# A change to a kernel

A Trainium2 kernel in raw Bass. Each change is traced through the code before it is run; then its result is given, and at the end why.

## The inputs

The reference program's inputs, by name, type and shape:

~~~text
L0_attn_x: float32 [2, 1024, 256]
L0_attn_W_K: float32 [16, 128, 256]
L0_attn_W_Q: float32 [16, 128, 256]
L0_attn_W_V: float32 [16, 128, 256]
L0_attn_W_O: float32 [256, 2048]
L0_ffn_router_weight: float32 [32, 256]
L0_ffn_e_score_correction_bias: float32 [32]
L0_ffn_gate_proj: float32 [32, 128, 256]
L0_ffn_up_proj: float32 [32, 128, 256]
L0_ffn_down_proj: float32 [32, 256, 128]
L0_ffn_shared_gate: float32 [256, 256]
L0_ffn_shared_up: float32 [256, 256]
L0_ffn_shared_down: float32 [256, 256]
~~~

## The kernel

This version passes the check below. Parts that the changes do not touch are left out, as marked.

~~~python
import concourse.bass as bass
import numpy as np
from concourse import mybir
from contextlib import ExitStack
F32 = mybir.dt.float32
F32R = mybir.dt.float32r
BF16 = mybir.dt.bfloat16
ALU = mybir.AluOpType
ACT = mybir.ActivationFunctionType
AX = mybir.AxisListType
P = 128
B, S, D = 2, 1024, 256
H, DH = 16, 128
E, I, SI = 32, 128, 256
G, TOPG, TOPK = 8, 4, 8
SCALE = 2.5
EPS = 1e-5
MASKED = -1.0e30
NEVER = -3.0e38
ND = D // P
NT = S // P
NQ = 512
NC = S // NQ
BC = NQ // P
PAIRS = H // 2
EX = E + SI // I
PAIR = """
# ... lines 28 to 32 left out
START = """
# ... lines 34 to 36 left out
MIDDLE = """
# ... lines 38 to 43 left out
ROUTE = """
# ... lines 45 to 50 left out
LAST = """
# ... lines 52 to 56 left out
def items(order):
    return [(w[0], *(int(i) for i in w[1:].split(".")), *([0] * ("." not in w))) for w in order.split()]
PROJ = [(1, "q", 0), (1, "k", 0), (1, "q", 1), (1, "k", 1),
        (0, "q", 0), (0, "k", 0), (0, "q", 1), (0, "k", 1)] + [(None, "v", n) for n in range(NT // 2)]
NX = len(PROJ)
X_OWN = 4
ROWS = 2 * NT
TRS = 2 * (BC + NT)
BANKED = TRS + 2 * 2 * NC
NP = B * PAIRS
STATS, APPLY = 2 * BC + 1, BC + 4
TILES = 96
PT = TILES // 2
WORD = 16
BIG = 16384.0
GU = 2 * ND * I
RING, WC = 8, 2 * GU
PRE, WITH_PRE = 6, 5
PRE_LAST = EX - PRE * WITH_PRE
NEWTON = range(NC, B * NC + 2)
NS = B * NT
NTASK = NS + B * PT
LEAD, DEALT_BEHIND = 4, (26, 34, 42, 50)
NSH = SI // I
TAIL = 36
COMBINE = NT + PT + 6
LAST_ROUTED = NT + B * PT - 1
BY_DVE = 5
BY_PE = NT - BY_DVE
ADDS = NT * TOPK + BY_DVE * TOPK
YQ, XQ, GATHERS = 4, 4, 60
SCATTER_FROM, GATHER_FROM = 15, 15 + NT * TOPK // 2
def dealt():
    shared = [("s", 0, i) for i in range(NT)]
    result = shared[:LEAD]
    del shared[:LEAD]
    for u in range(B * PT):
        result.append(("m", *divmod(u, PT)))
        if u in DEALT_BEHIND:
            result.append(shared.pop(0))
    return result + shared + [("s", 1, i) for i in range(NT)]
TASKS = dealt()
def is_rows(g):
    return g < NTASK and TASKS[g][0] == "m"
def routed_at(u):
    return TASKS.index(("m", *divmod(u, PT)))
def step_items(n):
    result = [("A", n + 2, 0)] * (n + 2 < NTASK) + [("E", n + 4, 0)] * is_rows(n + 4)
    return result + [("B", n + 1, 0)] * (n + 1 < NTASK) + [("C", n, 0)]
# ... lines 106 to 119 left out
def tail_items():
    result, late = [], [("F", 1, k * NT + t) for k in range(TOPK) for t in range(BY_DVE)]
    for n in range(TAIL, NTASK):
        if n >= LAST_ROUTED:
            result += late[:BY_DVE]
            del late[:BY_DVE]
        result += step_items(n)
        if n >= COMBINE and 2 * (n - COMBINE) < NT * TOPK:
            result += [("F", 0, 2 * (n - COMBINE)), ("F", 0, 2 * (n - COMBINE) + 1)]
        if n > LAST_ROUTED:
            result += [("D", t, n - LAST_ROUTED - 1) for t in range(BY_DVE, NT)]
    return result + late + [("S", t, 0) for t in range(BY_DVE, NT)]
def woven(order, extra):
    result = list(order)
    for n, item in reversed(list(enumerate(extra))):
        result.insert((n + 1) * len(order) // (len(extra) + 1), item)
    return result
START, PAIR, MIDDLE = items(START), items(PAIR), items(MIDDLE)
ROUTE, LAST = items(ROUTE), items(LAST) + after_attention()
SLOTS = woven(PAIR, [("G", 0, n) for n in range(10)] + [("K", 0, 0), ("Q", 0, 0)])
DISPATCH = woven(PAIR, [("K", 0, n) for n in range(1, 7)] + [("J", 0, 0), ("Z", 0, 0)]
                 + [("K", 0, n) for n in range(7, 19)])
def flat(t):
    return t[:, :, :].rearrange("p a b -> p (a b)")
def walk(order):
    count = {"TW": 0, "V": 0, "XYLMQJZ": 0}
    for kind, k, n in order:
        group = next((g for g in count if kind in g), None)
        yield kind, k, n, count.get(group)
        if group:
            count[group] += 1
def count_of(order, what):
    return next(m for *item, m in walk(order) if tuple(item) == what)
def t_count(k, n):
    return [0, BC, BC + NT, 2 * BC + NT][k] + n
def uses(order):
    return sum(kind in "XYLMQJZ" for kind, _, _ in order)
def runs():
    result, x_before = [], uses(START)
    for first, end, order in [(0, PAIRS - 1, PAIR), (PAIRS - 1, PAIRS, MIDDLE), (PAIRS, PAIRS + 1, ROUTE),
                              (PAIRS + 1, PAIRS + 2, SLOTS), (PAIRS + 2, PAIRS + 3, DISPATCH),
                              (PAIRS + 3, NP - 1, PAIR),
                              (NP - 1, NP, LAST)]:
        result.append((first, end, order, x_before))
        x_before += (end - first) * uses(order)
    return result
RUNS = runs()
X_ROUTE, X_SLOTS, X_DISPATCH, X_LAST = RUNS[2][3], RUNS[3][3], RUNS[4][3], RUNS[-1][3]
def each_pair(engine, pair, unroll_from=NP, loop_to=NP):
    for first, end, order, x_before in RUNS:
        b = first // PAIRS
        if end - first == 1 or first >= unroll_from:
            for p in range(first, end):
                pair(b, p, order, (p - first) * NX + x_before)
        else:
            with engine.Fori(first, min(end, loop_to) if first < loop_to else end) as p:
                pair(b, p, order, (p - first) * NX + x_before)
            for p in range(loop_to, end) if first < loop_to else ():
                pair(b, p, order, (p - first) * NX + x_before)
def pow_count(q):
    return sum(5 if n in NEWTON else 1 for n in range(q))
def apply_count(q):
    return sum(BC if n in NEWTON else APPLY for n in range(q))
def norm_of(order, half):
    return half + B * NC if order in (ROUTE, LAST) else half
def gathered(i):
    return i % NT, i // NT
def scored(k):
    return ((k + 1) // 2) % 2, (k + 1) % 2, k == 3
def width(r):
    return P * (r + 1)
def layer(nc, x, w_a, w_b, w_o, router, bias, experts, out):
    with ExitStack() as ctx:
        build(nc, ctx, x, w_a, w_b, w_o, router, bias, experts, out)
def build(nc, ctx, x, w_a, w_b, w_o, router, bias, experts, out):
    def sb(name, shape, dt=F32, until=ctx):
        return until.enter_context(nc.sbuf_tensor(name, shape, dt))
    def sem(name):
        return ctx.enter_context(nc.semaphore("s_" + name))
    ws = nc.dram_tensor("ws", [EX, P, 2 * GU], F32, kind="Internal").ap()
    xs = [nc.dram_tensor(f"xs_{b}", [TILES * P, D], F32, kind="Internal").ap() for b in range(B)]
# ... lines 201 to 205 left out
    zero, neg_half = sb("zero", [P, 1]), sb("neg_half", [P, 1])
# ... lines 207 to 217 left out
    score, biased = sb("score", [P, NT, E]), sb("biased", [P, NT, E])
    pair_a, pair_b, group = sb("pair_a", [P, NT, G]), sb("pair_b", [P, NT, G]), sb("group", [P, NT, G])
    rank, kept = sb("rank", [P, NT, G]), sb("kept", [P, NT, G])
    best, taken = sb("best", [P, NT, 8]), sb("taken", [P, NT, E])
    total, inv_total = sb("total", [P, NT]), sb("inv_total", [P, NT])
    coeff = sb("coeff", [P, NT, E])
    below, thr = sb("below", [P, E, E], BF16), sb("thr", [P, NT])
    tri, ones = sb("tri", [P, P], BF16), sb("ones", [P, P], BF16)
    chosen, seen = sb("chosen", [P, NT, E], BF16), sb("seen", [P, NT + 1, E], BF16)
    slots = [sb(f"slots{b}", [P, NT, TOPK], mybir.dt.int32) for b in range(B)]
    ck = [sb(f"ck{b}", [P, NT, TOPK]) for b in range(B)]
    tiles, base, end = sb("tiles", [P, E]), sb("base", [P, E]), sb("end", [P, E])
    number_int = sb("number_int", [1, TILES], mybir.dt.int32)[:, :]
    number, owner = sb("number", [1, TILES]), sb("owner", [1, TILES])
    need = [sb(f"need{b}", [1, TOPK], mybir.dt.int32) for b in range(B)]
    owners = [sb(f"owners{b}", [1, TILES // WORD], mybir.dt.int32) for b in range(B)]
    bit, gain = sb("bit", [1, TILES]), sb("gain", [1, TILES])
    bits = sb("bits", [1, TILES // WORD])
    ends = [sb(f"ends{b}", [1, E], mybir.dt.int32) for b in range(B)]
    expT_b1, counts_b1 = raw_a[0:E, :], raw_b[:, 0:(NT + 1) * E]
    with ExitStack() as attention:
        prob = [sb(f"prob{c}", [P, BC, NQ * (c + 1)], F32, attention) for c in range(NC)]
        pT_hi = [sb(f"pT_hi{n}", [P, NQ], F32R, attention) for n in range(3)]
        pT_lo = [sb(f"pT_lo{n}", [P, NQ], F32R, attention) for n in range(3)]
        split_to = [sb(f"split_to{n}", [P, 2 * GU + 2 * D], F32R, attention) for n in range(2)]
        raw = [sb(f"raw{n}", [P, GU + D], F32, attention) for n in range(2)]
        v_hi = [sb(f"v_hi{a}", [P, NT, DH], F32R, attention) for a in range(2)]
        v_lo = [sb(f"v_lo{a}", [P, NT, DH], F32R, attention) for a in range(2)]
        v_raw = sb("v_raw", [P, NT, DH], F32, attention)
        q_hi = [sb(f"q_hi{a}", [P, S], F32R, attention) for a in range(2)]
        q_lo = [sb(f"q_lo{a}", [P, S], F32R, attention) for a in range(2)]
        k_hi = [sb(f"k_hi{a}", [P, S], F32R, attention) for a in range(2)]
        k_lo = [sb(f"k_lo{a}", [P, S], F32R, attention) for a in range(2)]
        b_hi, b_lo = [sb(w, [P, 512], F32R, attention) for w in ("b_hi", "b_lo")]
        raw_o = sb("raw_o", [P, 2, D], F32, attention)
        o_hi = [sb(f"o_hi{a}", [P, D], F32R, attention) for a in range(2)]
        o_lo = [sb(f"o_lo{a}", [P, D], F32R, attention) for a in range(2)]
        pL_hi, pL_lo = [sb(w, [P, 2 * P], F32R, attention) for w in ("pL_hi", "pL_lo")]
        z_hi, z_lo = [sb(w, [P, NQ], F32R, attention) for w in ("z_hi", "z_lo")]
    with ExitStack() as routing:
        sb("below_split", [P, 6 * S + 6 * NQ], F32, routing)
        room_b0 = [sb(f"room{n}", [P, S], F32, routing) for n in range(3)]
        counts_b0 = sb("counts", [P, (NT + 1) * E], F32, routing)
        expT_b0 = sb("expT", [E, S], F32, routing)
    ring_cols = sb("ring", [P, RING * WC], F32R)
    above_ring = sb("above_ring", [P, 4 * D])
    shared_gu = [sb(f"shared_gu{n}", [P, 2 * GU], F32R)[:, :] for n in range(NSH)]
# ... lines 265 to 290 left out
    ps_s = [ctx.enter_context(nc.psum_tensor(f"ps_s{n}", [P, S], F32)) for n in range(2)]
    ps_t = [ctx.enter_context(nc.psum_tensor(f"ps_t{n}", [P, NQ], F32)) for n in range(2)]
    ps_z = ctx.enter_context(nc.psum_tensor("ps_z", [P, NQ], F32))
    ps_x = ctx.enter_context(nc.psum_tensor("ps_x", [P, NQ], F32))
# ... lines 295 to 299 left out
    s_const, s_load = sem("const"), [sem(f"load{n}") for n in range(B * NT // 2)]
# ... lines 301 to 304 left out
    s_a, s_b, s_v1 = sem("split_a"), sem("split_b"), sem("split_v1")
    s_o = [sem(f"split_o{a}") for a in range(2)]
    s_pool = sem("pool_hi")
    s_scores, s_max, s_exp = sem("scores"), sem("max"), sem("exp")
    s_bank, s_hi, s_bank_free = sem("bank"), sem("pT_hi"), sem("bank_free")
    s_pv = sem("pv")
# ... lines 311 to 321 left out
    s_y, s_y_out, s_y_add = sem("y"), sem("y_out"), sem("y_add")
    s_y_shared, s_shared = sem("y_shared"), sem("shared")
    s_ys = [sem(f"ys{n}") for n in range(YQ)]
    s_yg, s_acc = [sem(f"yg{n}") for n in range(GATHERS)], sem("acc")
    s_diagonal, s_sum = sem("diagonal"), sem("sum")
    s_need = sem("need")
    s_out = [sem(f"out{b}") for b in range(B)]
    EXP0, BANK0, PV0, X0, O0 = 2, 2, 3, 1, 1
    WS0, YS0 = 16, 16
    CONSTS = 25 + WORD
    X_SCORES = [X0 + x_before + count_of(order, ("M", b, 0)) + 1
                for b, (order, x_before) in enumerate([(ROUTE, X_ROUTE), (LAST, X_LAST)])]
    X_RANKS = [X0 + x_before + count_of(order, ("Q", b, 0)) + 1
               for b, (order, x_before) in enumerate([(SLOTS, X_SLOTS), (LAST, X_LAST)])]
    X_NEED = [X0 + x_before + count_of(order, ("Z", b, 0)) + 1
              for b, (order, x_before) in enumerate([(DISPATCH, X_DISPATCH), (LAST, X_LAST)])]
    X_TOKENS = X0 + X_LAST + count_of(LAST, ("Y", 2 * NC - 1, ND - 1)) + 1
    def done(g):
        what, b, i = TASKS[g]
        return (s_y, 2 * (b * PT + i) + 2) if what == "m" else (s_y_shared, b * NT + i + 1)
    def y_done(b, t):
        return b * TILES + t
    block = ctx.enter_context(nc.Block())
    @block.sync
    def _(sp):
# ... lines 347 to 353 left out
        for n in range(2):
            sp.dma_start(raw[n][:, 0:GU], experts[n][:, 0:GU]).then_inc(s_raw[n], 16)
            sp.sem_inc(s_ws[n], WS0)
        sp.wait_ge(s_const, CONSTS)
        def store_split(e, p, k, last):
            sp.wait_ge(s_pre, p * PRE + k + 1)
            sp.dma_start(ws[e], split_to[k % 2][:, 0:2 * GU].bitcast(F32)).then_inc(s_ws[k % 2], 16)
            if not last:
                sp.dma_start(raw[k % 2][:, 0:GU], experts[e + 2][:, 0:GU]).then_inc(s_raw[k % 2], 16)
        def pair(p, now, then, count, fill):
            sp.wait_ge(s_a, 2 * (p + 1))
            if then is not None:
# ... lines 366 to 392 left out
        def relay(b, place):
            sp.wait_ge(s_ring[place % RING if b == 0 else (-1 - place) % RING],
                       32 * (place // RING + (1 if b == 0 else E // RING)))
            sp.sem_inc(s_w, 1)
        def load(slot, which):
            sp.dma_start(ring[slot].bitcast(F32), ws[which]).then_inc(s_ring[slot], 16)
            sp.dma_start(ring_down[slot], experts[which][:, GU:]).then_inc(s_ring[slot], 16)
        def until_done(b, e):
            until = sp.value_load(ends[b][0:1, e:e + 1], min_val=0, max_val=TILES)
            sp.wait_ge(s_y, until + y_done(b, 0))
        sp.wait_ge(s_tables, 1)
        for n in range(NSH):
            sp.dma_start(shared_gu[n].bitcast(F32), ws[E + n]).then_inc(s_shared, 16)
            sp.dma_start(shared_down[n], experts[E + n][:, GU:]).then_inc(s_shared, 16)
        sp.wait_ge(s_pv, PV0 + NP * TRS)
        for e in range(E):
            if e >= RING:
# ... lines 410 to 433 left out
    def _(pool):
        pool.memset(ident[:, :], 0.0).then_inc(s_const, 1)
        pool.memset(neg_half[:, :], -0.5).then_inc(s_const, 1)
        pool.memset(zero[:, :], 0.0).then_inc(s_const, 1)
        pool.memset(ident_bf[:, :], 0.0).then_inc(s_const, 1)
        pool.memset(causal[:, :], 0.0).then_inc(s_const, 1)
# ... lines 440 to 446 left out
        for signal in s_ys:
            pool.sem_inc(signal, YS0)
        def split(hi, lo, src, count, done):
            pool.tensor_tensor(hi, src, zero[:, 0:1].to_broadcast([P, src.shape[-1]]),
                               ALU.add).then_inc(s_pool, 1)
            pool.wait_ge(s_pool, count + 1)
            pool.tensor_tensor(lo, src, hi.bitcast(F32), ALU.subtract).then_inc(done, 1)
        def power(q):
            pool.wait_ge(s_stats, (q + 1) * STATS)
            k, own = q % 2, pow_count(q)
            pool.tensor_tensor(inv[:, k, :], var[:, k, :],
                               neg_half[:, 0:1].to_broadcast([P, BC]), ALU.pow).then_inc(s_pow, 1)
            if q not in NEWTON:
                return
            pool.wait_ge(s_apply, apply_count(q - 1))
            pool.wait_ge(s_pow, own + 1)
            pool.tensor_tensor(tmp[:, k, :], inv[:, k, :], inv[:, k, :], ALU.mult).then_inc(s_pow, 1)
            pool.wait_ge(s_pow, own + 2)
            pool.tensor_tensor(tmp2[:, k, :], tmp[:, k, :], var[:, k, :], ALU.mult).then_inc(s_pow, 1)
            pool.wait_ge(s_pow, own + 3)
            pool.tensor_scalar(tmp[:, k, :], tmp2[:, k, :], -0.5, 1.5, ALU.mult, ALU.add).then_inc(s_pow, 1)
            pool.wait_ge(s_pow, own + 4)
            pool.tensor_tensor(scale[:, k, :], inv[:, k, :], tmp[:, k, :], ALU.mult).then_inc(s_pow, 1)
        def split_a(count):
            for part in range(2):
                at = slice(part * 512, (part + 1) * 512)
                split(a_hi[:, at], a_lo[:, at], raw_a[:, at], count + part, s_a)
        power(0)
        power(1)
        pool.wait_ge(s_apply, APPLY - BC)
        pool.wait_ge(s_raw_a, 16)
        split_a(0)
        pool.wait_ge(s_raw_b, 16)
        split(b_hi[:, :], b_lo[:, :], raw_b[:, :], 2, s_b)
        pool.wait_ge(s_raw_o[0], 16)
        split(o_hi[0][:, :], o_lo[0][:, :], raw_o[:, 0, :], 3, s_o[0])
        pool.wait_ge(s_in, 32)
        split(flat(rw_hi), flat(rw_lo), flat(rw), 4, s_router)
        pool.memset(pL_hi[:, 0:P].bitcast(F32), 0.0).then_inc(s_const, 1)
        pool.memset(pL_lo[:, 0:P].bitcast(F32), 0.0).then_inc(s_const, 1)
        pool.memset(flat(taken), 0.0).then_inc(s_const, 1)
        pool.memset(ones[:, :], 1.0).then_inc(s_const, 1)
        pool.memset(seen[:, 0, :], 0.0).then_inc(s_const, 1)
        pool.memset(tri[:, :], 1.0).then_inc(s_const, 1)
        pool.memset(below[:, :, :], 1.0).then_inc(s_const, 1)
        pool.memset(earlier[:, :, :], 1.0).then_inc(s_const, 1)
        pool.memset(gain[:, :], 0.0).then_inc(s_const, 1)
        for i in range(WORD):
            pool.memset(bit[:, :].rearrange("p (w i) -> p w i", i=WORD)[:, :, i],
                        float(2 ** (4 + i)) if i else 0.0).then_inc(s_const, 1)
        pool.iota(number_int, pattern=[[1, TILES]], base=0, channel_multiplier=0).then_inc(s_const, 1)
        pool.iota(thr_int, pattern=[[P, NT]], base=0, channel_multiplier=0).then_inc(s_const, 1)
        pool.wait_ge(s_const, 18 + 1 + WORD)
        pool.tensor_copy(number[:, :], number_int).then_inc(s_const, 1)
        pool.tensor_copy(thr[:, 1:], thr_int[:, 1:]).then_inc(s_const, 1)
        pool.memset(thr[:, 0:1], -1.0).then_inc(s_const, 1)
        pool.affine_select(out=tri[:, :], in_=tri[:, :], compare_op=ALU.is_gt, fill=0.0,
                           base=0, pattern=[[1, P]], channel_multiplier=-1).then_inc(s_const, 1)
        pool.affine_select(out=below[:, :, :], in_=below[:, :, :], compare_op=ALU.is_gt, fill=0.0,
                           base=0, pattern=[[1, E], [-1, E]], channel_multiplier=0).then_inc(s_const, 1)
        pool.affine_select(out=earlier[:, :, :], in_=earlier[:, :, :], compare_op=ALU.is_gt, fill=0.0,
                           base=0, pattern=[[1, G], [-1, G]], channel_multiplier=0).then_inc(s_const, 1)
        def split_v1(p, count, x_before):
            pool.wait_ge(s_x_free, x_before + X0)
            pool.wait_ge(s_pv, PV0 + p * TRS)
            split(flat(v_hi[1]), flat(v_lo[1]), flat(v_raw), count, s_v1)
        def split_o1(p, count):
            pool.wait_ge(s_raw_o[1], 16 * p + 16)
            pool.wait_ge(s_bank, p * BANKED + 1)
            split(o_hi[1][:, :], o_lo[1][:, :], raw_o[:, 1, :], count, s_o[1])
        def pre_split(p, k, count):
            pool.wait_ge(s_raw[k % 2], 16 * (PRE // 2 * p + k // 2) + 16)
            pool.wait_ge(s_ws[k % 2], 16 * (PRE // 2 * p + k // 2) + WS0)
            split(split_to[k % 2][:, 0:GU], split_to[k % 2][:, GU:2 * GU], raw[k % 2][:, 0:GU], count, s_pre)
        def scatter(b, i):
            t, k = divmod(i, TOPK)
            pool.indirect_dma_start(
                xs[b], bass.IndirectOffsetOnAxis(ap=slots[b][:, t, k:k + 1], axis=0),
                xn[:, t, :], None).then_inc(s_xs[b], 16)
        def paced_scatters(p, values, done):
            for n, v in enumerate(values):
                pool.wait_ge(s_pv, PV0 + p * TRS + v)
                scatter(0, (p - PAIRS - 3) * 16 + done + n)
        def pair(b, p, order, x_before):
            early = b == 0
            looped = not isinstance(p, int)
            own = PRE if looped and early else PRE_LAST * (not looped and p == WITH_PRE)
            n = (6 + PRE) * p + 5 if own else 6 * p + 5 + EX
            if order is not LAST:
                pool.wait_ge(s_raw_a, 16 * p + 32)
                pool.wait_ge(s_x, x_before)
                split_a(n)
                n += 2
                if order is MIDDLE:
                    power(2)
                    power(3)
                elif order is ROUTE:
                    power(4)
                    power(5)
                if own:
                    pre_split(p, 0, n)
                    n += 1
            split_v1(p, n, x_before)
            split_o1(p, n + 1)
            n += 2
            for k in range(1, min(own, 3)):
                pre_split(p, k, n)
                n += 1
            if order is LAST:
                return
            dispatching = not early and p >= PAIRS + 3
            if dispatching:
                if p == PAIRS + 3:
                    pool.wait_ge(s_slots, 1)
# ... lines 561 to 567 left out
            pool.wait_ge(s_raw_o[0], 16 * p + 32)
            pool.wait_ge(s_pv, PV0 + p * TRS + t_count(2, 0) + 1)
            split(o_hi[0][:, :], o_lo[0][:, :], raw_o[:, 0, :], n + 1, s_o[0])
            n += 2
# ... lines 572 to 579 left out
        def behind_task(g):
            pool.wait_ge(*done(g))
        def gather(b, i):
            t, k = gathered(i)
            n = (b * NT * TOPK + i) % GATHERS
            pool.indirect_dma_start(
                yg[n], None, xs[b],
                bass.IndirectOffsetOnAxis(ap=slots[b][:, t, k:k + 1], axis=0)).then_inc(s_yg[n], 16)
# ... lines 588 to 608 left out
    def _(pe):
        pe.sem_inc(s_pv, PV0)
        pe.wait_ge(s_const, 8)
        def three(to, w_hi, w_lo, m_hi, m_lo, start, stop, joins=False):
            pe.matmul(to, w_hi, m_hi, start=start, stop=False, skip_group_check=joins)
            pe.matmul(to, w_hi, m_lo, start=False, stop=False, skip_group_check=joins)
            return pe.matmul(to, w_lo, m_hi, start=False, stop=stop, skip_group_check=joins)
        def transpose_xn(q, d, bank):
            for t in range(BC):
                pe.wait_ge(s_apply, apply_count(q + 1) - BC + t + 1)
                last = pe.transpose(bank[:, t * P:(t + 1) * P],
                                    xn[:, q % NC * BC + t, d * P:(d + 1) * P], ident[:, :])
            last.then_inc(s_x, 1)
# ... lines 622 to 658 left out
        def transpose(c, n, bank, use, rows):
            pe.wait_ge(s_bank_free, use + BANK0 - 1)
            pe.wait_ge(s_exp, rows + EXP0)
            for j in range(max(n - c * BC, 0), BC):
                last = pe.transpose(bank[:, j * P:(j + 1) * P], prob[c][:, j, n * P:(n + 1) * P],
                                    ident[:, :])
            last.then_inc(s_bank, 1)
        def times_v(a, c, n, t, t_use):
            pe.wait_ge(s_bank_free, t_use + BANK0 + 1)
            diag = max(n - c * BC, 0)
            if diag == BC - 1:
                m_hi, m_lo, q0 = pL_hi[:, :], pL_lo[:, :], (BC - 2) * P
            else:
                q0 = diag * P
                m_hi, m_lo = pT_hi[t % 3][:, q0:], pT_lo[t % 3][:, q0:]
            three(ps_z[:, q0:], v_hi[a][:, n, :], v_lo[a][:, n, :], m_hi, m_lo, n == 0,
                  n == (c + 1) * BC - 1).then_inc(s_pv, 1)
        def project_out(a, n, bank, use, chunk, weights):
            pe.wait_ge(s_bank_free, use + BANK0 - 1)
            pe.wait_ge(s_z_lo, chunk)
            pe.wait_ge(s_o[a], weights)
            for j in range(2):
                q = slice((2 * n + j) * P, (2 * n + j + 1) * P)
                last = three(bank[:, j * D:(j + 1) * D], z_hi[:, q], z_lo[:, q],
                             o_hi[a][:, :], o_lo[a][:, :], True, True)
            last.then_inc(s_bank, 1)
        def attend(kind, k, n, m, p, order, x_before):
# ... lines 686 to 694 left out
            elif kind == "V":
                if a == 1 and n == 0:
                    pe.wait_ge(s_v1, p + 1)
                times_v(a, c, n, m, p * BANKED + count_of(order, ("T", k, n)))
            elif kind == "W":
                project_out(a, n, ps_t[m % 2], p * BANKED + m, p * 4 + k + 1,
                            p + 1 if a == 0 else p + 1 + O0)
        def logits(b, c, to):
            at = slice(b * S + c * NQ, b * S + (c + 1) * NQ)
            for d in range(ND):
                last = three(to[0:E, :], rw_hi[:, d, :], rw_lo[:, d, :], xT_hi[:, d, at],
                             xT_lo[:, d, at], d == 0, d == ND - 1)
            last.then_inc(s_x, 1)
        def transpose_scores(to, b):
            for t in range(NT):
                last = pe.transpose(to[:, t * E:(t + 1) * E], expT[b][:, t * P:(t + 1) * P],
                                    ident[0:E, 0:E])
            last.then_inc(s_x, 1)
        def count_ranks(b):
            pe.wait_ge(s_seen, b + 1)
            pe.matmul(ps_x[:, 0:NT * E], ones[:, :], seen[:, 0:NT, :].rearrange("p t e -> p (t e)"),
                      start=True, stop=False)
            pe.matmul(ps_x[:, 0:NT * E], tri[:, :], flat(chosen), start=False, stop=True)
            pe.matmul(ps_x[:, NT * E:(NT + 1) * E], ones[:, :], seen[:, NT, :],
                      start=True, stop=True).then_inc(s_x, 1)
        def turn(to, t, rows):
            pe.transpose(to, t, ident[0:rows, 0:rows]).then_inc(s_x, 1)
        weights, downs, at_tile = {}, {}, {}
        def expert(b, j):
            w, n = divmod(j, WORD)
            if n == 0:
                word = pe.value_load(owners[b][0:1, w:w + 1], min_val=0, max_val=2 ** (WORD + 4) - 1)
                at_tile["word"], at_tile["expert"] = word, pe.snap(word & (E - 1))
            else:
                at_tile["expert"] = pe.snap(at_tile["expert"] + (at_tile["growth"] & 1), min_val=0,
                                            max_val=E - 1)
            at_tile["growth"] = at_tile["word"] >> (5 + n)
            return at_tile["expert"]
# ... lines 733 to 762 left out
        def transpose_rows(g):
            _, b, i = TASKS[g]
            u = b * PT + i
            if u % 2 == 0:
                pe.wait_ge(s_xq[u // 2 % XQ], 16 * (u // 2 // XQ) + 16)
            for j in range(2):
                for d in range(ND):
                    at = (j * ND + d) * P
                    last = pe.transpose(ps_xT[u % 2][:, at:at + P],
                                        xq[u // 2 % XQ][:, u % 2 * 2 + j, d * P:(d + 1) * P], ident[:, :])
            last.then_inc(s_xT, 1)
        def transpose_h(g):
            if g == 0:
                pe.wait_ge(s_bank_free, BANK0 + NP * BANKED)
            else:
                pe.wait_ge(s_hT_out, g)
            pe.wait_ge(s_h, g + 1)
            for j in range(2):
                last = pe.transpose(ps_hT[:, j * I:(j + 1) * I], h[g % 2][:, j * I:(j + 1) * I], ident[:, :])
            last.then_inc(s_hT, 1)
# ... lines 783 to 804 left out
        def moe(kind, g):
            if kind == "A":
                gate_up(g)
            elif kind == "B":
                transpose_h(g)
            elif kind == "C":
                down(g)
            elif kind == "E":
                transpose_rows(g)
        for kind, k, n, m in walk(START):
# ... lines 815 to 823 left out
            elif kind == "R":
                scores(0, n, n, count_of(START, ("X", X_OWN + 1, 0)) + 1)
        pe.wait_ge(s_const, CONSTS)
        pe.wait_ge(s_router, 1)
        def pair(b, p, order, x_before):
# ... lines 829 to 854 left out
        def add_gathered(t, k):
            j, i = k * BY_PE + t - BY_DVE, NT * TOPK + k * NT + t
            if j == 0:
                pe.wait_ge(s_xs_lo, B * PT)
            pe.wait_ge(s_diagonal, j + 1)
            pe.wait_ge(s_yg[i % GATHERS], 16 * (i // GATHERS) + 16)
            pe.matmul(ps_sum[t - BY_DVE], diagonal[:, j % 8, :], yg[i % GATHERS], start=k == 0,
                      stop=k == TOPK - 1).then_inc(s_sum, 1)
# ... lines 863 to 868 left out
    def _(act):
# ... lines 870 to 873 left out
        def xn_high(half, d, bank, use):
            act.wait_ge(s_x, use + 1)
            act.activation(xT_hi[:, d, half * NQ:(half + 1) * NQ], bank[:, :],
                           ACT.Copy).then_inc(s_x_hi, 1)
        def project(n, bank, use):
            a, what, part = PROJ[n]
            act.wait_ge(s_x, use + 1)
            if what == "v":
                src = bank[:, :].rearrange("p (t a h) -> p a t h", t=2, a=2)
                t = slice(2 * part, 2 * part + 2)
                act.activation(v_raw[:, t, :], src[:, 1], ACT.Copy)
                act.activation(v_hi[0][:, t, :], src[:, 0], ACT.Copy).then_inc(s_x_hi, 1)
            elif what == "q":
                act.activation(q_hi[a][:, part * NQ:(part + 1) * NQ], bank[:, :], ACT.Copy,
                               scale=DH ** -0.5).then_inc(s_x_hi, 1)
            else:
                act.activation(k_hi[a][:, part * NQ:(part + 1) * NQ], bank[:, :],
                               ACT.Copy).then_inc(s_x_hi, 1)
        def exponentials(r, row):
            act.wait_ge(s_max, row + 1)
            c, j = r // BC, r % BC
            act.activation(prob[c][:, j, 0:width(r)], ps_s[r % 2][:, 0:width(r)], ACT.Exp,
                           bias=neg_max[:, r:r + 1],
                           accum_out=row_sum[:, c, j:j + 1]).then_inc(s_exp, 1)
        def attend(kind, k, n, m, p):
            c = k % 2
            if kind == "R":
                na, c_, is_next = scored(k)
                r = c_ * BC + n
                exponentials(r, (p + 1) * ROWS + r if is_next else p * ROWS + na * NT + r)
            elif kind == "T":
                t = t_count(k, n)
                act.wait_ge(s_bank, p * BANKED + m + 1)
                act.wait_ge(s_pv, p * TRS + t + PV0 - 2)
                j = max(n - c * BC, 0)
                to = pL_hi[:, P:] if j == BC - 1 else pT_hi[t % 3][:, j * P:]
                act.activation(to, ps_t[m % 2][:, j * P:], ACT.Copy).then_inc(s_hi, 1)
            elif kind == "V" and n == (c + 1) * BC - 1:
                act.wait_ge(s_pv, p * TRS + m + PV0 + 1)
                act.activation(z_hi[:, :], ps_z[:, :], ACT.Copy).then_inc(s_z_hi, 1)
        def load_rows(q):
            b, i = divmod(q, PT // 2)
            if i == 0:
                act.wait_ge(s_xs[b], 16 * NT * TOPK)
            act.dma_start(xq[q % XQ], xs[b][i * NQ:(i + 1) * NQ, :].rearrange("(t p) d -> p t d", p=P))\
                .then_inc(s_xq[q % XQ], 16)
        def rows_due(u):
            q = u // 2 + XQ
            if u % 2 == 0 or q >= B * PT // 2 or PT // 2 <= q < PT // 2 + XQ - 2:
                return []
            return range(PT // 2, q + 1) if q == PT // 2 + XQ - 2 else [q]
        def store_rows(q):
            b, i = divmod(q, PT // 2)
            act.wait_ge(s_y_out, 2 * q + 2)
            act.dma_start(xs[b][i * NQ:(i + 1) * NQ, :].rearrange("(t p) d -> p t d", p=P),
                          yq[q % YQ].rearrange("p (t d) -> p t d", d=D)).then_inc(s_ys[q % YQ], 16)
        def moe(kind, g):
# ... lines 931 to 940 left out
            elif kind == "B":
                act.wait_ge(s_hT, g + 1)
                if g >= 2:
                    act.wait_ge(*done(g - 2))
                act.activation(hT[g % 2], ps_hT, ACT.Copy).then_inc(s_hT_out, 1)
                if g >= 2 and g - 2 != LAST_ROUTED and is_rows(g - 2) and TASKS[g - 2][2] % 2:
                    store_rows((TASKS[g - 2][1] * PT + TASKS[g - 2][2]) // 2)
            elif kind == "C" and what == "m":
# ... lines 949 to 952 left out
                act.activation(yq[q % YQ][:, u % 2 * NQ:(u % 2 + 1) * NQ], ps_y[g % 2],
                               ACT.Copy).then_inc(s_y_out, 1)
                if g == LAST_ROUTED:
                    store_rows(u // 2)
            elif kind == "E":
                act.wait_ge(s_xT, u + 1)
                act.wait_ge(s_gu, 1 if u < 2 else routed_at(u - 2) + 1)
                act.activation(xs_hi[u % 2], ps_xT[u % 2], ACT.Copy).then_inc(s_xs_hi, 1)
                for q in rows_due(u):
                    load_rows(q)
# ... lines 963 to 970 left out
        def pair(_, p, order, x_before):
            for kind, k, n, m in walk(order):
# ... lines 973 to 980 left out
                elif kind == "M":
                    act.wait_ge(s_x, x_before + m + 1)
                    act.activation(flat(score), ps_x[:, 0:NT * E], ACT.Copy).then_inc(s_x_hi, 1)
                elif kind == "Q":
                    act.wait_ge(s_x, x_before + m + 1)
# ... lines 986 to 1007 left out
    def _(dve):
        dve.sem_inc(s_bank_free, BANK0)
        dve.sem_inc(s_x_free, X0)
        def norm(q, stage):
# ... lines 1012 to 1014 left out
            if stage < 2:
# ... lines 1016 to 1018 left out
                if stage == 1:
                    dve.wait_ge(s_stats, own + BC)
                    for t in range(BC):
                        dve.bn_aggr(mv[:, k, t, :], stats[:, k, t, :]).then_inc(s_stats, 1)
                    dve.wait_ge(s_stats, own + 2 * BC)
                    dve.tensor_scalar(var[:, k, :], mv[:, k, :, 1], EPS, None,
                                      ALU.add).then_inc(s_stats, 1)
                return
            if stage == 2:
                own = apply_count(q)
                dve.wait_ge(s_pow, pow_count(q + 1))
                if q not in NEWTON:
                    dve.tensor_tensor(tmp[:, k, :], inv[:, k, :], inv[:, k, :],
                                      ALU.mult).then_inc(s_apply, 1)
                    dve.wait_ge(s_apply, own + 1)
                    dve.tensor_tensor(tmp2[:, k, :], tmp[:, k, :], var[:, k, :],
                                      ALU.mult).then_inc(s_apply, 1)
                    dve.wait_ge(s_apply, own + 2)
                    dve.tensor_scalar(tmp[:, k, :], tmp2[:, k, :], -0.5, 1.5, ALU.mult, ALU.add)\
                        .then_inc(s_apply, 1)
                    dve.wait_ge(s_apply, own + 3)
                    dve.tensor_tensor(scale[:, k, :], inv[:, k, :], tmp[:, k, :],
                                      ALU.mult).then_inc(s_apply, 1)
                    dve.wait_ge(s_apply, own + 4)
            for t in range(2 * stage - 4, 2 * stage - 2):
                dve.tensor_scalar(xn[:, q % NC * BC + t, :], acc[:, tile + t, :], mv[:, k, t, 0:1],
                                  scale[:, k, t:t + 1], ALU.subtract, ALU.mult).then_inc(s_apply, 1)
        def xn_low(half, d, bank, use):
            at = slice(half * NQ, (half + 1) * NQ)
            dve.wait_ge(s_x_hi, use + 1)
            dve.tensor_tensor(xT_lo[:, d, at], bank[:, :], xT_hi[:, d, at].bitcast(F32),
                              ALU.subtract).then_inc(s_x_free, 1)
        def project(n, bank, use):
            a, what, part = PROJ[n]
            dve.wait_ge(s_x_hi, use + 1)
            if what == "v":
                src = bank[:, :].rearrange("p (t a h) -> p a t h", t=2, a=2)
                t = slice(2 * part, 2 * part + 2)
                dve.tensor_tensor(v_lo[0][:, t, :], src[:, 0], v_hi[0][:, t, :].bitcast(F32),
                                  ALU.subtract).then_inc(s_x_free, 1)
            elif what == "q":
                at = slice(part * NQ, (part + 1) * NQ)
                dve.scalar_tensor_tensor(q_lo[a][:, at], bank[:, :], DH ** -0.5,
                                         q_hi[a][:, at].bitcast(F32), ALU.mult,
                                         ALU.subtract).then_inc(s_x_free, 1)
            else:
                at = slice(part * NQ, (part + 1) * NQ)
                dve.tensor_tensor(k_lo[a][:, at], bank[:, :], k_hi[a][:, at].bitcast(F32),
                                  ALU.subtract).then_inc(s_x_free, 1)
        def maximum(r, row):
            dve.wait_ge(s_scores, row + 1)
            dve.tensor_reduce(neg_max[:, r:r + 1], ps_s[r % 2][:, 0:width(r)], AX.X, ALU.max,
                              negate=True).then_inc(s_max, 1)
        def attend(kind, k, n, m, b, p):
            a, c = k // 2, k % 2
            if kind == "R":
                na, c_, is_next = scored(k)
                r = c_ * BC + n
                maximum(r, (p + 1) * ROWS + r if is_next else p * ROWS + na * NT + r)
            elif kind == "T":
                t = t_count(k, n)
                j = max(n - c * BC, 0)
                hi = pL_hi[:, P:] if j == BC - 1 else pT_hi[t % 3][:, j * P:]
                lo = pL_lo[:, P:] if j == BC - 1 else pT_lo[t % 3][:, j * P:]
                dve.wait_ge(s_hi, p * TRS + t + 1)
                dve.tensor_tensor(lo, ps_t[m % 2][:, j * P:], hi.bitcast(F32),
                                  ALU.subtract).then_inc(s_bank_free, 1)
                if n == 0:
                    dve.reciprocal(inv_sum[:, c, :], row_sum[:, c, :]).then_inc(s_inv, 1)
            elif kind == "V" and n == (c + 1) * BC - 1:
                dve.wait_ge(s_z_hi, p * 4 + k + 1)
                dve.tensor_tensor(z_lo[:, :], ps_z[:, :], z_hi[:, :].bitcast(F32),
                                  ALU.subtract).then_inc(s_z_lo, 1)
            elif kind == "W":
                dve.wait_ge(s_bank, p * BANKED + m + 1)
                dve.wait_ge(s_inv, p * 4 + k + 1)
                for j in range(2):
                    q = 2 * n + j
                    to = acc[:, b * NT + c * BC + q, :]
                    last = dve.scalar_tensor_tensor(
                        to, ps_t[m % 2][:, j * D:(j + 1) * D], inv_sum[:, c, q:q + 1],
                        to, ALU.mult, ALU.add)
                last.then_inc(s_bank_free, 1)
        routed = 0
        def step(*instructions):
            nonlocal routed
            for instruction in instructions:
                instruction.then_inc(s_route, 1)
            routed += len(instructions)
        def ready():
            dve.wait_ge(s_route, routed)
        m4 = biased[:, :, :].rearrange("p t (g k) -> p t g k", k=E // G)
        def route(b, stage):
# ... lines 1112 to 1129 left out
            elif stage == 3:
                if b == 0:
                    for n in range(2):
                        dve.wait_ge(s_ws[n], 16 * (EX // 2) + WS0)
                    dve.wait_ge(s_zeroed, 16 * B * PAIRS)
                above, level = rank_parts[b]
# ... lines 1136 to 1248 left out
        def last_write(b, t, signal, count):
            if (b, t) in written:
                dve.wait_ge(*written[b, t])
            written[b, t] = signal, count
# ... lines 1253 to 1274 left out
        def combine(b, i):
            t, k = gathered(i)
            at = b * NT * TOPK + i
            dve.wait_ge(s_yg[at % GATHERS], 16 * (at // GATHERS) + 16)
            last_write(b, t, s_acc, at + 1 if b == 0 else NT * TOPK + k * BY_DVE + t + 1)
            to = acc[:, b * NT + t, :]
            dve.scalar_tensor_tensor(to, yg[at % GATHERS], ck[b][:, t, k:k + 1], to,
                                     ALU.mult, ALU.add).then_inc(s_acc, 1)
# ... lines 1283 to 1349 left out
def kernel(**inputs):
    import concourse.bacc as bacc
    from concourse.bass_utils import run_bass_kernel_spmd
    def by_chunk(w):
        w = np.swapaxes(w, -1, -2)
        w = w.reshape(*w.shape[:-2], ND, P, w.shape[-1])
        return np.swapaxes(w, -3, -2)
# ... lines 1357 to 1362 left out
    def shared(w):
        return w.reshape(SI // I, I, D)
# ... lines 1365 to 1380 left out
    args = [nc.dram_tensor(k, v.shape, mybir.dt.from_np(v.dtype), kind="ExternalInput").ap()
            for k, v in arrays.items()]
    out = nc.dram_tensor("out_dram", (B, S, D), F32, kind="ExternalOutput").ap()
# ... lines 1384 to 1387 left out
~~~

## The check

Each version is built for the chip and then run in the instruction-level simulator with its race detector on. The run must end, and the outputs must be finite and agree with the reference within bounds. A version can fail by a data race, a semaphore race, a deadlock, NaN or inf, wrong values, a read of memory that it has not written, or a refusal by the build. The simulator fills memory that was never written with NaN and refuses most reads of bytes that still belong to an earlier tile.

## Change 1, to the kernel above

~~~diff
--- before.py
+++ after.py
@@ -227,7 +227,7 @@
     slots = [sb(f"slots{b}", [P, NT, TOPK], mybir.dt.int32) for b in range(B)]
     ck = [sb(f"ck{b}", [P, NT, TOPK]) for b in range(B)]
     tiles, base, end = sb("tiles", [P, E]), sb("base", [P, E]), sb("end", [P, E])
-    number_int = sb("number_int", [1, TILES], mybir.dt.int32)[:, :]
+    number_int = flat(score)[0:1, 0:TILES].bitcast(mybir.dt.int32)
     number, owner = sb("number", [1, TILES]), sb("owner", [1, TILES])
     need = [sb(f"need{b}", [1, TOPK], mybir.dt.int32) for b in range(B)]
     owners = [sb(f"owners{b}", [1, TILES // WORD], mybir.dt.int32) for b in range(B)]
@@ -252,7 +252,8 @@
         raw_o = sb("raw_o", [P, 2, D], F32, attention)
         o_hi = [sb(f"o_hi{a}", [P, D], F32R, attention) for a in range(2)]
         o_lo = [sb(f"o_lo{a}", [P, D], F32R, attention) for a in range(2)]
-        pL_hi, pL_lo = [sb(w, [P, 2 * P], F32R, attention) for w in ("pL_hi", "pL_lo")]
+        pL, turn_mark = sb("pL", [P, P], F32, attention), sb("turn_mark", [P, 1], F32, attention)
+        v_last = [sb(f"v_last{a}", [P, NC, DH], F32, attention) for a in range(2)]
         z_hi, z_lo = [sb(w, [P, NQ], F32R, attention) for w in ("z_hi", "z_lo")]
     with ExitStack() as routing:
         sb("below_split", [P, 6 * S + 6 * NQ], F32, routing)
@@ -328,7 +329,7 @@
     s_out = [sem(f"out{b}") for b in range(B)]
     EXP0, BANK0, PV0, X0, O0 = 2, 2, 3, 1, 1
     WS0, YS0 = 16, 16
-    CONSTS = 25 + WORD
+    CONSTS = 23 + WORD
     X_SCORES = [X0 + x_before + count_of(order, ("M", b, 0)) + 1
                 for b, (order, x_before) in enumerate([(ROUTE, X_ROUTE), (LAST, X_LAST)])]
     X_RANKS = [X0 + x_before + count_of(order, ("Q", b, 0)) + 1
@@ -482,8 +483,6 @@
         split(o_hi[0][:, :], o_lo[0][:, :], raw_o[:, 0, :], 3, s_o[0])
         pool.wait_ge(s_in, 32)
         split(flat(rw_hi), flat(rw_lo), flat(rw), 4, s_router)
-        pool.memset(pL_hi[:, 0:P].bitcast(F32), 0.0).then_inc(s_const, 1)
-        pool.memset(pL_lo[:, 0:P].bitcast(F32), 0.0).then_inc(s_const, 1)
         pool.memset(flat(taken), 0.0).then_inc(s_const, 1)
         pool.memset(ones[:, :], 1.0).then_inc(s_const, 1)
         pool.memset(seen[:, 0, :], 0.0).then_inc(s_const, 1)
@@ -496,7 +495,7 @@
                         float(2 ** (4 + i)) if i else 0.0).then_inc(s_const, 1)
         pool.iota(number_int, pattern=[[1, TILES]], base=0, channel_multiplier=0).then_inc(s_const, 1)
         pool.iota(thr_int, pattern=[[P, NT]], base=0, channel_multiplier=0).then_inc(s_const, 1)
-        pool.wait_ge(s_const, 18 + 1 + WORD)
+        pool.wait_ge(s_const, 16 + 1 + WORD)
         pool.tensor_copy(number[:, :], number_int).then_inc(s_const, 1)
         pool.tensor_copy(thr[:, 1:], thr_int[:, 1:]).then_inc(s_const, 1)
         pool.memset(thr[:, 0:1], -1.0).then_inc(s_const, 1)
@@ -509,7 +508,9 @@
         def split_v1(p, count, x_before):
             pool.wait_ge(s_x_free, x_before + X0)
             pool.wait_ge(s_pv, PV0 + p * TRS)
-            split(flat(v_hi[1]), flat(v_lo[1]), flat(v_raw), count, s_v1)
+            pool.tensor_tensor(v_last[1][:, :, :], v_raw[:, BC - 1::BC, :],
+                               zero[:, 0:1].unsqueeze(2).to_broadcast([P, NC, DH]), ALU.add).then_inc(s_pool, 1)
+            split(flat(v_hi[1]), flat(v_lo[1]), flat(v_raw), count + 1, s_v1)
         def split_o1(p, count):
             pool.wait_ge(s_raw_o[1], 16 * p + 16)
             pool.wait_ge(s_bank, p * BANKED + 1)
@@ -531,7 +532,7 @@
             early = b == 0
             looped = not isinstance(p, int)
             own = PRE if looped and early else PRE_LAST * (not looped and p == WITH_PRE)
-            n = (6 + PRE) * p + 5 if own else 6 * p + 5 + EX
+            n = (7 + PRE) * p + 5 if own else 7 * p + 5 + EX
             if order is not LAST:
                 pool.wait_ge(s_raw_a, 16 * p + 32)
                 pool.wait_ge(s_x, x_before)
@@ -547,8 +548,8 @@
                     pre_split(p, 0, n)
                     n += 1
             split_v1(p, n, x_before)
-            split_o1(p, n + 1)
-            n += 2
+            split_o1(p, n + 2)
+            n += 3
             for k in range(1, min(own, 3)):
                 pre_split(p, k, n)
                 n += 1
@@ -665,14 +666,13 @@
             last.then_inc(s_bank, 1)
         def times_v(a, c, n, t, t_use):
             pe.wait_ge(s_bank_free, t_use + BANK0 + 1)
-            diag = max(n - c * BC, 0)
-            if diag == BC - 1:
-                m_hi, m_lo, q0 = pL_hi[:, :], pL_lo[:, :], (BC - 2) * P
-            else:
-                q0 = diag * P
-                m_hi, m_lo = pT_hi[t % 3][:, q0:], pT_lo[t % 3][:, q0:]
+            q0 = max(n - c * BC, 0) * P
+            if n == (c + 1) * BC - 1:
+                pe.matmul(ps_z[:, q0:], v_last[a][:, c, :], pL[:, :], start=False, stop=True).then_inc(s_pv, 1)
+                return
+            m_hi, m_lo = pT_hi[t % 3][:, q0:], pT_lo[t % 3][:, q0:]
             three(ps_z[:, q0:], v_hi[a][:, n, :], v_lo[a][:, n, :], m_hi, m_lo, n == 0,
-                  n == (c + 1) * BC - 1).then_inc(s_pv, 1)
+                  False).then_inc(s_pv, 1)
         def project_out(a, n, bank, use, chunk, weights):
             pe.wait_ge(s_bank_free, use + BANK0 - 1)
             pe.wait_ge(s_z_lo, chunk)
@@ -882,6 +882,8 @@
                 src = bank[:, :].rearrange("p (t a h) -> p a t h", t=2, a=2)
                 t = slice(2 * part, 2 * part + 2)
                 act.activation(v_raw[:, t, :], src[:, 1], ACT.Copy)
+                if part % 2:
+                    act.activation(v_last[0][:, part // 2, :], src[:, 0, 1], ACT.Copy)
                 act.activation(v_hi[0][:, t, :], src[:, 0], ACT.Copy).then_inc(s_x_hi, 1)
             elif what == "q":
                 act.activation(q_hi[a][:, part * NQ:(part + 1) * NQ], bank[:, :], ACT.Copy,
@@ -906,7 +908,7 @@
                 act.wait_ge(s_bank, p * BANKED + m + 1)
                 act.wait_ge(s_pv, p * TRS + t + PV0 - 2)
                 j = max(n - c * BC, 0)
-                to = pL_hi[:, P:] if j == BC - 1 else pT_hi[t % 3][:, j * P:]
+                to = pL[:, :] if j == BC - 1 else pT_hi[t % 3][:, j * P:]
                 act.activation(to, ps_t[m % 2][:, j * P:], ACT.Copy).then_inc(s_hi, 1)
             elif kind == "V" and n == (c + 1) * BC - 1:
                 act.wait_ge(s_pv, p * TRS + m + PV0 + 1)
@@ -1078,11 +1080,13 @@
             elif kind == "T":
                 t = t_count(k, n)
                 j = max(n - c * BC, 0)
-                hi = pL_hi[:, P:] if j == BC - 1 else pT_hi[t % 3][:, j * P:]
-                lo = pL_lo[:, P:] if j == BC - 1 else pT_lo[t % 3][:, j * P:]
                 dve.wait_ge(s_hi, p * TRS + t + 1)
-                dve.tensor_tensor(lo, ps_t[m % 2][:, j * P:], hi.bitcast(F32),
-                                  ALU.subtract).then_inc(s_bank_free, 1)
+                if j == BC - 1:
+                    dve.tensor_copy(turn_mark[:, :], pL[:, 0:1]).then_inc(s_bank_free, 1)
+                else:
+                    dve.tensor_tensor(pT_lo[t % 3][:, j * P:], ps_t[m % 2][:, j * P:],
+                                      pT_hi[t % 3][:, j * P:].bitcast(F32),
+                                      ALU.subtract).then_inc(s_bank_free, 1)
                 if n == 0:
                     dve.reciprocal(inv_sum[:, c, :], row_sum[:, c, :]).then_inc(s_inv, 1)
             elif kind == "V" and n == (c + 1) * BC - 1:
~~~

### Trace

**Step 1. The diff in order.**
- `number_int`: from its own `[1, TILES]` int32 tensor to `flat(score)[0:1, 0:96]` bitcast.
- Allocation: `pL_hi`, `pL_lo` (F32R, 256 columns each) go. `pL` (128), `turn_mark` (1) and `v_last[0..1]` (256 each), all F32, come in.
- `CONSTS` falls from 41 to 39, two memsets go, and Pool's wait falls from 35 to 33.
- `split_v1`: an extra Pool op writes `v_last[1]` with one more `s_pool` increment. Bases go from 6 to 7 per pair, with `n + 2` and `n += 3`.
- `times_v`: the last n of each chunk becomes one F32 matmul into `ps_z[:, 384:512]`.
- ACT `project`: an extra write to `v_last[0]` for odd `part`. ACT "T" writes `pL`.
- DVE "T": for j == 3, a copy of `pL[:, 0:1]` to `turn_mark` increments `s_bank_free`.

**Step 2. Constants count.** The wait of 35 before the change is 8 increments (the number PE waits for), 9 memsets from `pL_hi` to `gain`, 16 bits and 2 iotas. Now it is 8 + 7 + 16 + 2 = 33 = `16 + 1 + WORD`. Six more ops (two copies, one memset, three selects) give 39 = `23 + WORD`. Both waits are exact.

**Step 3. Can `score` be overwritten while `number_int` is live?** The range needs 96 of 256 columns on partition 0. The iota writes it, `wait_ge(s_const, 33)` orders the `tensor_copy` after it, and the copy's increment is one of the 39. PE executes `pe.wait_ge(s_const, CONSTS)` before the pairs. ACT's "M" write of `score` waits for `s_x` from `transpose_scores` in ROUTE, behind that wait. The printed reader of the integers is that copy alone. The definition of `thr_int` is left out, so another alias of the same bytes cannot be excluded from print.

**Step 4. `s_pool` arithmetic.** START uses counts 0 to 4, so 5. Pair 0: own = 6, n = 5, `split_a` takes 5 and 6, `pre_split` 7, and `split_v1` is called with 8. The new op brings the total to 9. `split(..., count + 1)` then adds one and waits for 10, exactly. `split_o1` gets n + 2 = 10 and its increment makes 11. Then n = 11, which fits.
- A pair now has 2 + 2 + 1 + 2 = 7, plus PRE. Pair 1 starts at 13 + 5 = 18.
- Pair 5, with own = 4, starts at 13·5 + 5 = 70. It ends at 81, and pair 6 starts at 42 + 5 + 34 = 81.
- Pair 15 (LAST) starts at 105 + 39 = 144 and calls `split_v1` directly.
Part of Pool's `pair` is left out, but its base advances with the printed counts.

**Step 5. `v_last[1]`: source, ordering, legality.** `v_raw[:, 3::4, :]` picks tiles 3 and 7, shape [P, 2, 128], matching both the broadcast and the output. All operands are SBUF, so Pool may use them. The read of `v_raw` stays behind the `s_x_free` wait. The split's wait for count + 2 requires the new op's increment too, so `s_v1` is posted only after `v_last[1]` has landed. PE waits `s_v1 >= p + 1` at a == 1, n == 0. The next overwrite waits `PV0 + p * TRS`, that is, all 24 products of the previous pair, which still post one increment each. No gap between cores arises: input and output share partitions.

**Step 6. `v_last[0]`.** With src as p a t h, `src[:, 0, 1]` is tile 2·part + 1. Part 1 gives tile 3 into slot 0 and part 3 gives tile 7 into slot 1. The write has no increment, but precedes the `v_hi[0]` activation that posts `s_x_hi`. ScalarE's queue is strict FIFO per the Trainium skill's PSUM page. DVE's `s_x_free` follows that signal. Is an early overwrite possible? Tile 3 of `v_hi[0]` is read at k = 1, n = 3, later than `v_last[0]` slot 0 at k = 0, n = 3. Tile 7 was formerly read at the same product that reads slot 1 now. The projection order that protects `v_hi[0]` protects these reads. Each address range has a writer before its first use.

**Step 7. `pL` as a single buffer.** It is used at t = 3, 11, 15 and 23 of a pair. ACT waits for `p*24 + t + PV0 - 2`, meaning t - 2 completed products. At t = 11, nine are complete, covering index 3. At t = 15, thirteen cover index 11. At t = 23, 21 cover 15. In the next pair t = 3 requires 25 counted from the old base, covering 23. The smallest gap is 4 and the wait needs 3.

**Step 8. Releasing the bank through `turn_mark`.** Could PE read `pL` too early, or refill `ps_t` under ACT? ACT's copy posts `s_hi`, DVE waits `p * TRS + t + 1`, and its copy posts `s_bank_free`. PE's product waits `t_use + BANK0 + 1`. ACT's PSUM read and its `pL` write are complete by then. DVE's read of `pL` precedes PE's product, hence the next ACT write. Repeated writes of `turn_mark` are ordered through `s_bank_free`, PE, `s_bank`, ACT and `s_hi`. Every T still gives exactly one `s_bank_free`.

**Step 9. The F32 matmul.** For c = 0, n = 3 and for c = 1, n = 7, q0 = 384; output and `pL` are both 128 wide. The n = 0 group started over all 512 columns, so the written bits at 384 and up are set and `start=False` adds, as the skill's PSUM page describes. Both operands are F32 and the product sums in fp32 PSUM. The former zero half added nothing to columns 256 to 383, so the mathematics is unchanged. The matmul with the stop writes a subrange, 128 columns of 512; before, it wrote 256 columns of 512. `pL` is no longer split, yet holds the full transposed probabilities, and `v_last` the full values: hi·hi, hi·lo and lo·hi are all included.

**Step 10. Space and overlays.** The attention stack grows from 512 to 641 columns, 516 bytes; removing `number_int` returns 384. The net is 132 bytes per partition before any padding. `z_hi` and `z_lo` move up 129 columns relative to the stack, before any padding. `ring`, `above_ring` and `shared_gu` cover 11264 columns, ending where `split_to` ends, and `room`, `counts` and `expT` stop inside `raw`. None reaches `pL` or `z`. The tensors of lines 265 to 290 may lie there; they are left out and the total cannot be formed.

**Step 11. Forecast.** No printed line gives a fault. The riskiest new access is PE's read of `v_last[1]`, closed by the wait for `s_pool` inside `split` before `s_v1`. Next is the single `pL`, closed by ACT's `s_pv` wait. What remains is the unseen overlay and the close space budget. The version should pass.

Verdict before the run: it passes the check (chance of passing: 80 in 100).

### Result

The version passed the check. It also gave the right result on a Trainium2 chip.

## Why change 1 passed

A near version failed with a semaphore race:

~~~text
SemaphoreRace: PE (I-3925) waits for semaphore $129 s_bank_free >= 15, which can be met by DVE (I-21209) (incremented it to 15) and also by DVE (I-21213) (incremented it to 16): on hardware the wait may pass after either.
~~~

From that version to this one:

~~~diff
--- before.py
+++ after.py
@@ -253,5 +253,5 @@
         o_hi = [sb(f"o_hi{a}", [P, D], F32R, attention) for a in range(2)]
         o_lo = [sb(f"o_lo{a}", [P, D], F32R, attention) for a in range(2)]
-        pL = sb("pL", [P, P], F32, attention)
+        pL, turn_mark = sb("pL", [P, P], F32, attention), sb("turn_mark", [P, 1], F32, attention)
         v_last = [sb(f"v_last{a}", [P, NC, DH], F32, attention) for a in range(2)]
         z_hi, z_lo = [sb(w, [P, NQ], F32R, attention) for w in ("z_hi", "z_lo")]
@@ -1083,5 +1083,5 @@
                 dve.wait_ge(s_hi, p * TRS + t + 1)
                 if j == BC - 1:
-                    dve.sem_inc(s_bank_free, 1)
+                    dve.tensor_copy(turn_mark[:, :], pL[:, 0:1]).then_inc(s_bank_free, 1)
                 else:
                     dve.tensor_tensor(pT_lo[t % 3][:, j * P:], ps_t[m % 2][:, j * P:],
~~~

The most fragile place is the last "T" of a chunk, where DVE no longer computes a low half but must still release one count of `s_bank_free`. PE reads that semaphore as an ordered count, for example `pe.wait_ge(s_bank_free, t_use + BANK0 + 1)`. The deciding rule is on the PSUM skill page: a semaphore op runs on the sequencer, which waits only until earlier engine instructions are dispatched, while an increment attached to an engine instruction fires on its completion.

The near version had `dve.sem_inc(s_bank_free, 1)` there. Its preceding wait on `s_hi` proves ACT's copy, not completion of DVE's earlier `tensor_tensor`. The message says PE's wait for 15 can be met by I-21209 or I-21213. It does not name their source lines; likely one is the bare increment and the other a neighbouring DVE operation's completion. PE could then count a release whose low half or bank read was unfinished.

Here `dve.tensor_copy(turn_mark[:, :], pL[:, 0:1]).then_inc(s_bank_free, 1)` puts that release on an engine instruction. The same page calls VectorE's queue strict FIFO, so the release takes its place among the other completions. The old kernel was protected by the increment on its `pL_lo` subtraction. The near version on a chip: not run.

The trace in hindsight. The forecast was right. Step 8 came nearest: it followed `s_hi`, the copy and `s_bank_free`, and counted one release per "T". It did not ask why the release needs an engine instruction, so the main risk was only partly closed.

Step 10 is false in "cover 11264 columns, ending where `split_to` ends". The sum 8192 + 1024 + 2048 = 11264 holds, but `prob` takes 6144, `pT_hi` and `pT_lo` 3072, and `split_to` 3072, ending at 12288. The conclusion that the ring region misses `pL` still stands.

Steps 3 and 10 left aliases and space open on left-out lines; the pass settles that the build fits and that no overlay broke this check.

To carry over. When a change removes the engine operation that carried a counted release, check that its replacement increments on completion in the same engine's order; a bare `sem_inc` can overtake earlier operations still in flight.
